# A change to a kernel

A Trainium2 kernel in Tile for eight cores. Each change is traced through the code before it is run; then its result is given, and at the end why.

## The inputs

From the reference program:

~~~python
kernel_name = 'mk_prb_d1_jaxref_r8_9ae71d'
_drawn_inputs = setup_float32
def setup_float32(seed: int=0):
    np.random.seed(seed)
    _w = jnp.asarray
    def _L0_attn_setup():
        import jax, jax.numpy as jnp
        import numpy as np
        IN_DIM = 128
        OUT_DIM = 128
        key = jax.random.key(0)
        ks = jax.random.split(key, 7)
        B, S = (4, 256)
        x = jax.random.normal(ks[0], (B, S, IN_DIM), dtype=jnp.float32)
        s = 1.0 / np.sqrt(IN_DIM)
        Wk = jax.random.uniform(ks[1], (OUT_DIM, IN_DIM), minval=-s, maxval=s, dtype=jnp.float32)
        Wq = jax.random.uniform(ks[2], (OUT_DIM, IN_DIM), minval=-s, maxval=s, dtype=jnp.float32)
        Wv = jax.random.uniform(ks[3], (OUT_DIM, IN_DIM), minval=-s, maxval=s, dtype=jnp.float32)
        bk = jax.random.uniform(ks[4], (OUT_DIM,), minval=-s, maxval=s, dtype=jnp.float32)
        bq = jax.random.uniform(ks[5], (OUT_DIM,), minval=-s, maxval=s, dtype=jnp.float32)
        bv = jax.random.uniform(ks[6], (OUT_DIM,), minval=-s, maxval=s, dtype=jnp.float32)
        return {'x': x, 'Wk': Wk, 'bk': bk, 'Wq': Wq, 'bq': bq, 'Wv': Wv, 'bv': bv}
    _L0_attn_in = _L0_attn_setup()
    def _L0_ffn_setup():
        import jax, jax.numpy as jnp
        import numpy as np
        D_MODEL = 128
        D_HIDDEN = 512
        NUM_BANKS = 16
        NUM_SELECTED = 2
        key = jax.random.key(0)
        ks = jax.random.split(key, 7)
        s = 0.02
        return {'tensor': jax.random.normal(ks[0], (4, 128, D_MODEL), dtype=jnp.float32), 'Wr': jax.random.normal(ks[1], (D_MODEL, NUM_BANKS), dtype=jnp.float32) * s, 'br': jnp.zeros((NUM_BANKS,), dtype=jnp.float32), 'W1': jax.random.normal(ks[2], (NUM_BANKS, D_MODEL, D_HIDDEN), dtype=jnp.float32) * s, 'b1': jnp.zeros((NUM_BANKS, D_HIDDEN), dtype=jnp.float32), 'W2': jax.random.normal(ks[3], (NUM_BANKS, D_HIDDEN, D_MODEL), dtype=jnp.float32) * s, 'b2': jnp.zeros((NUM_BANKS, D_MODEL), dtype=jnp.float32)}
    _L0_ffn_in = _L0_ffn_setup()
    _d = {'L0_attn_x': _L0_attn_in['x'], 'L0_attn_Wk': _L0_attn_in['Wk'], 'L0_attn_bk': _L0_attn_in['bk'], 'L0_attn_Wq': _L0_attn_in['Wq'], 'L0_attn_bq': _L0_attn_in['bq'], 'L0_attn_Wv': _L0_attn_in['Wv'], 'L0_attn_bv': _L0_attn_in['bv'], 'L0_ffn_Wr': _L0_ffn_in['Wr'], 'L0_ffn_br': _L0_ffn_in['br'], 'L0_ffn_W1': _L0_ffn_in['W1'], 'L0_ffn_b1': _L0_ffn_in['b1'], 'L0_ffn_W2': _L0_ffn_in['W2'], 'L0_ffn_b2': _L0_ffn_in['b2']}
    _x0 = _d['L0_attn_x']
    _d['L0_attn_x'] = jax.random.normal(jax.random.fold_in(jax.random.key(0), 1), (2, 1024, 128), dtype=_x0.dtype)
    del _x0
    return _d
def setup_float32(seed=0):
    import zlib
    import numpy as np
    out = dict(_drawn_inputs(seed))
    spreads = {'L0_ffn_br': (0.0, 0.617), 'L0_ffn_b1': (0.0, 0.8), 'L0_ffn_b2': (0.0, 0.621)}
    factors = {'L0_attn_bk': 64.0,
     'L0_attn_bq': 30.672,
     'L0_ffn_Wr': 3.811,
     'L0_ffn_W1': 7.095,
     'L0_ffn_W2': 5.466,
     'L0_attn_Wq': 3.09}
    for name, (base, spread) in spreads.items():
        noise = np.random.default_rng([zlib.crc32(name.encode()), seed]).standard_normal(out[name].shape)
        drawn = base * np.exp(spread * noise) if base else spread * noise
        out[name] = jnp.asarray(drawn.astype(out[name].dtype))
    for name, factor in factors.items():
        out[name] = (out[name] * factor).astype(out[name].dtype)
    return out
def setup_inputs():
    return {k: jnp.asarray(v).astype(jnp.bfloat16) for k, v in setup_float32(0).items()}
~~~

## The kernel

This version passes the check below.

~~~python
import numpy as np
from concourse import bass, mybir
BF = mybir.dt.bfloat16
F16 = mybir.dt.float16
F32 = mybir.dt.float32
I32 = mybir.dt.int32
U32 = mybir.dt.uint32
AF = mybir.ActivationFunctionType
OP = mybir.AluOpType
AX = mybir.AxisListType
ET = mybir.EngineType
NE, D, H = 16, 128, 512
W = 64
NX = 7
EPS = 1e-5
SCALE = D ** -0.5
def input_shard_spec():
    return {"L0_attn_x": ("core_a", None, None)}
def _mask_table():
    i = np.arange(128)[:, None]
    cols = np.concatenate([4 * np.arange(128) + s for s in range(4)])[None, :]
    t = np.stack([np.where(4 * i + j >= cols, 0.0, -1e30) for j in range(4)])
    return np.concatenate([t, t], 0).astype(np.float32)
class _Plan:
    LAT = 0.15
    def __init__(self, engines, banks):
        self.free, self.banks, self.ops = dict(engines), banks, []
    def add(self, opts, fn, reads=(), writes=(), at=0.0, opens=None, first=0.0):
        self.ops.append(dict(opts=opts, fn=fn, reads=tuple(reads), writes=tuple(writes), at=at, opens=opens, boost=first))
    def run(self):
        ops, n = self.ops, len(self.ops)
        pool_of = {o["writes"][0]: o["opens"] for o in ops if o["opens"]}
        deps, succ, users = [set() for _ in ops], [set() for _ in ops], {}
        lastw, readers = {}, {}
        for i, o in enumerate(ops):
            for k in o["reads"]:
                if k in lastw:
                    deps[i].add(lastw[k])
                readers.setdefault(k, []).append(i)
            for k in o["writes"]:
                if k in lastw:
                    deps[i].add(lastw[k])
                deps[i].update(j for j in readers.get(k, []) if j != i)
                lastw[k], readers[k] = i, []
            for k in set(o["reads"]) | set(o["writes"]):
                if k in pool_of:
                    users.setdefault(k, set()).add(i)
        for i in range(n):
            for j in deps[i]:
                succ[j].add(i)
        rank = [0.0] * n
        for i in reversed(range(n)):
            c = min(d for _, d in ops[i]["opts"])
            rank[i] = c + max([rank[j] + self.LAT for j in succ[i]], default=0.0)
        for i in range(n):
            rank[i] += ops[i]["boost"]
        done, on, seq = {}, {}, []
        bank = {p: [0.0] * c for p, c in self.banks.items()}
        left = {k: set(u) for k, u in users.items()}
        todo = set(range(n))
        while todo:
            best = []
            for i in todo:
                if any(j in todo for j in deps[i]):
                    continue
                o = ops[i]
                t0 = o["at"]
                if o["opens"]:
                    if not bank[o["opens"]]:
                        continue
                    t0 = max(t0, min(bank[o["opens"]]) + self.LAT)
                for e, d in o["opts"]:
                    t = max([self.free[e], t0] + [done[j] + (self.LAT if on[j] != e else 0.06) for j in deps[i]])
                    best.append((t, e, d, i))
            assert best, "no bank can be opened"
            lo = min(b[0] for b in best)
            near = [b for b in best if b[0] <= lo + 0.08]
            t, e, d, i = max(near, key=lambda b: (rank[b[3]] - b[2], -b[0]))
            o = ops[i]
            todo.discard(i)
            self.free[e] = done[i] = t + d
            on[i] = e
            seq.append((i, e))
            if o["opens"]:
                bank[o["opens"]].remove(min(bank[o["opens"]]))
            for k in set(o["reads"]) | set(o["writes"]):
                if k in left:
                    left[k].discard(i)
                    if not left[k]:
                        bank[pool_of[k]].append(max(done[j] for j in users[k]))
        self.end = max(done.values())
        for i, e in seq:
            ops[i]["fn"](e)
def kernel(tc, ins, outs):
    nc = tc.nc
    V, A, G, T = nc.vector, nc.scalar, nc.gpsimd, nc.tensor
    out = outs[0]
    x = ins["L0_attn_x"].rearrange("b s d -> (b s) d")
    import ml_dtypes
    bf = ml_dtypes.bfloat16
    mtab = nc.inline_tensor(_mask_table().astype(bf).reshape(8 * 128, 512), name="mask_table")
    eye = np.eye(128)
    tri = (np.arange(128)[:, None] >= np.arange(128)[None, :]) * 1.0
    ctab = nc.inline_tensor(np.concatenate([eye, -tri, np.tile(np.arange(NE), (128, 1))], 1).astype(bf), name="const_table")
    with tc.sbuf_pool(name="sbuf", bufs=1) as pool, tc.sbuf_pool(name="hs", bufs=4) as hpool, tc.sbuf_pool(name="wx", bufs=4) as xpool, \
            tc.psum_pool(name="psh", bufs=3) as psh, tc.psum_pool(name="psy", bufs=2) as psy, \
            tc.psum_pool(name="psa", bufs=3) as psa:
        def sb(name, shape, dt=BF):
            return pool.tile(shape, dt, name=name)
        def ps(name, shape, dt=F32):
            return psa.tile(shape, dt, name=name, tag="a")
        xb = sb("xb", [128, 2, 4, D])
        xv = x.rearrange("(s i j) d -> i s j d", s=2, j=4)
        for s in range(2):
            nc.sync.dma_start(out=xb[:, s], in_=xv[:, s])
        cst = sb("cst", [128, 256 + NE])
        nc.sync.dma_start(out=cst[:], in_=ctab[:, :])
        ident, ntri, iof = cst[:, 0:128], cst[:, 128:256], cst[:, 256:]
        wr = sb("wr", [128, NE])
        nc.sync.dma_start(out=wr[:], in_=ins["L0_ffn_Wr"][:, :])
        br = sb("br", [128, NE])
        nc.sync.dma_start(out=br[:], in_=ins["L0_ffn_br"][:].partition_broadcast(128))
        w1, w2 = sb("w1", [128, NE, H]), sb("w2", [128, NE, 4, D])
        b1, b2 = sb("b1", [128, H]), sb("b2", [NE, D])
        wq, wk, wv = sb("wq", [128, 128]), sb("wk", [128, 128]), sb("wv", [128, 128])
        bq, bv, mask = sb("bq", [128, 1]), sb("bv", [128, D]), sb("mask", [128, 512])
        def wload(e0, e1):
            es = slice(e0, e1)
            nc.sync.dma_start(out=w1[:, es, :], in_=ins["L0_ffn_W1"][es].rearrange("e d h -> d e h"))
            nc.sync.dma_start(out=w2[:, es], in_=ins["L0_ffn_W2"][es].rearrange("e (p c) m -> p e c m", c=4))
        for e in range(0, 8, 2):
            wload(e, e + 2)
        mrow = nc.sync.partition_id()
        nc.sync.dma_start(out=mask[:], in_=mtab[bass.ds(mrow * 128, 128), :])
        nc.sync.dma_start(out=wv[:], in_=ins["L0_attn_Wv"][:, :])
        nc.sync.dma_start(out=b2[:], in_=ins["L0_ffn_b2"][:, :])
        nc.sync.dma_start(out=bv[:], in_=ins["L0_attn_bv"][:].partition_broadcast(128))
        for e in range(8, 14, 2):
            wload(e, e + 2)
        wload(14, 15)
        wload(15, 16)
        order = tc.manual_schedule(engines={ET.PE, ET.Activation, ET.DVE, ET.Pool})
        order.__enter__()
        A.preload_act_table_set("natural_log_exp_and_others")
        ones = sb("ones", [128, 128])
        V.memset(ones[:], 1.0)
        nones = sb("nones", [128, 128])
        V.memset(nones[:], -1.0)
        V.memset(b1[:], 0.0)
        zrow = sb("zrow", [128, NE], F32)
        V.memset(zrow[:], 0.0)
        epst = sb("epst", [128, 1], F32)
        V.memset(epst[:], EPS)
        stf = sb("stf", [1, NE + 1], F32)
        V.memset(stf[:, 0:1], 0.0)
        xsT, YT = sb("xsT", [128, 512 + W]), sb("YT", [128, 512 + W])
        V.memset(xsT[:, 512:], 0.0)
        iota = sb("iota", [128, 512], F16)
        G.iota(iota[:], pattern=[[1, 512]], base=0, channel_multiplier=0, allow_small_or_imprecise_dtypes=True)
        G.dma_start(out=bq[:], in_=ins["L0_attn_bq"].rearrange("(p o) -> p o", o=1))
        G.dma_start(out=wq[:], in_=ins["L0_attn_Wq"][:, :])
        G.dma_start(out=wk[:], in_=ins["L0_attn_Wk"][:, :])
        G.dma_start(out=b1[0:NE, :], in_=ins["L0_ffn_b1"][:, :])
        jv = V.partition_id() & 3
        wp = psy.tile([128, 128], F32, name="wp", tag="yp")
        def warm(n):
            for _ in range(n):
                T.matmul(wp[:], ones[:], ones[:], start=True, stop=True)
        warm(20)
        mvb = sb("mvb", [128, 8, 2], F32)
        stb = sb("stb", [128, 8, 6], F32)
        def kstat(k):
            V.bn_stats(stb[:, k, :], xb[:, k // 4, k % 4, :])
        def kaggr(k):
            V.bn_aggr(mvb[:, k, :], stb[:, k, :])
        xo = sb("xo", [128, 2, D])
        mvo = sb("mvo", [128, 2, 2], F32)
        sto = sb("sto", [128, 2, 6], F32)
        own = lambda s: V.tensor_copy(xo[:, s, :], xb[:, s, bass.ds(jv, 1), :].rearrange("p o d -> p (o d)"))
        own(0)
        V.bn_stats(sto[:, 0, :], xo[:, 0, :])
        own(1)
        V.bn_aggr(mvo[:, 0, :], sto[:, 0, :])
        V.bn_stats(sto[:, 1, :], xo[:, 1, :])
        V.bn_aggr(mvo[:, 1, :], sto[:, 1, :])
        tp = ps("tp", [128, 2, 128], BF)
        T.transpose(tp[:, 0, :], xo[:, 0, :], ident)
        T.transpose(tp[:, 1, :], xo[:, 1, :], ident)
        zp = ps("zp", [128, 3, NE])
        T.matmul(zp[:, 2, :], nones[:], wr[:], start=True, stop=True)
        warm(3)
        xT = sb("xT", [128, 2, 128])
        V.tensor_copy(xT[:], tp[:])
        lnv, rso, nmo = sb("lnv", [128, 2], F32), sb("rso", [128, 2], F32), sb("nmo", [128, 2], F32)
        A.activation(lnv[:], mvo[:, :, 1], AF.Ln, bias=epst[:])
        A.activation(rso[:], lnv[:], AF.Exp, scale=-0.5)
        ncs = sb("ncs", [128, NE], F32)
        V.tensor_copy(ncs[:], zp[:, 2, :])
        for t in range(2):
            T.matmul(zp[:, t, :], xT[:, t, :], wr[:], start=True, stop=True)
        warm(30)
        zc, lg = sb("zc", [128, 2, NE], F32), sb("lg", [128, 2, NE], F32)
        m8, i8 = sb("m8", [128, 2, 8], F32), sb("i8", [128, 2, 8], U32)
        for t in range(2):
            V.scalar_tensor_tensor(zc[:, t, :], ncs[:], mvo[:, t, 0:1], zp[:, t, :], OP.mult, OP.add)
        for t in range(2):
            V.scalar_tensor_tensor(lg[:, t, :], zc[:, t, :], rso[:, t:t + 1], br[:], OP.mult, OP.add)
        for t in range(2):
            V.max(m8[:, t, :], lg[:, t, :])
        V.scalar_tensor_tensor(nmo[:], mvo[:, :, 0], -1.0, rso[:], OP.mult, OP.mult)
        for t in range(2):
            V.max_index(i8[:, t, :], m8[:, t, :], lg[:, t, :])
        xno = sb("xno", [128, 2, D])
        for t in range(2):
            A.activation(xno[:, t, :], xo[:, t, :], AF.Identity, scale=rso[:, t:t + 1], bias=nmo[:, t:t + 1])
        og, og2 = sb("og", [128, 2, 2, 2, NE]), sb("og2", [128, 2, 2, NE])
        oh = og[:, 0]
        idx_b = i8[:, :, 0:2].unsqueeze(3).to_broadcast([128, 2, 2, NE])
        iof_b = iof.unsqueeze(1).unsqueeze(1).to_broadcast([128, 2, 2, NE])
        V.tensor_tensor(oh, iof_b, idx_b, OP.is_equal)
        V.tensor_tensor(og[:, 1], iof_b, idx_b, OP.is_ge)
        nm1 = sb("nm1", [128, 2], F32)
        V.tensor_scalar(nm1[:], m8[:, :, 0], -1.0, None, OP.mult)
        V.tensor_tensor(og2[:], og[:, :, :, 0, :], og[:, :, :, 1, :], OP.add)
        mm, gg = og2[:, 0], og2[:, 1]
        cp = ps("cp", [128, 3, NE])
        for o, terms in enumerate([[(ntri, mm[:, 0, :])], [(ntri, mm[:, 1, :]), (nones[:], mm[:, 0, :])], []]):
            terms = terms + [(ones[:], gg[:, 0, :]), (ones[:], gg[:, 1, :])]
            for i, (l, r) in enumerate(terms):
                T.matmul(cp[:, o, :], l, r, start=(i == 0), stop=(i == len(terms) - 1))
        xnT, mt, cb, qT = sb("xnT", [128, 256]), sb("mt", [128, 128]), sb("cb", [128, 1], F32), sb("qT", [128, 256])
        np_ = ps("np_", [128, 2, 128], BF)
        for t in range(2):
            T.transpose(np_[:, t, :], xno[:, t, :], ident)
        mp = ps("mp", [128, 128 + 1])
        T.matmul(mp[:, 0:128], wq[:], wk[:], start=True, stop=True)
        T.matmul(mp[:, 128:129], wk[:], bq[:], start=True, stop=True)
        warm(8)
        kstat(0)
        kstat(1)
        pm, pos = sb("pm", [128, 2, 2, NE], F32), sb("pos", [128, 2, 2], F32)
        V.tensor_tensor(pm[:], oh, cp[:, 0:2, :].unsqueeze(2).to_broadcast([128, 2, 2, NE]), OP.mult)
        kaggr(0)
        V.tensor_reduce(pos[:], pm[:], AX.X, OP.add)
        V.tensor_copy(stf[:, 1:], cp[0:1, 2, :])
        sti = sb("sti", [1, NE], I32)
        ex, e2, se = sb("ex", [128, 2, NE], F32), sb("e2", [128, 2], F32), sb("se", [128, 2], F32)
        gk = sb("gk", [128, 2, 2], F32)
        for t in range(2):
            A.activation(ex[:, t, :], lg[:, t, :], AF.Exp, bias=nm1[:, t:t + 1], accum_out=se[:, t:t + 1])
            A.activation(e2[:, t:t + 1], m8[:, t, 1:2], AF.Exp, bias=nm1[:, t:t + 1])
        A.activation(xnT[:], np_[:].rearrange("p t d -> p (t d)"), AF.Copy)
        A.activation(mt[:], mp[:, 0:128], AF.Copy)
        A.activation(cb[:], mp[:, 128:129], AF.Copy)
        qp = ps("qp", [128, 256])
        T.matmul(qp[:], mt[:], xnT[:], start=True, stop=True)
        A.activation(qT[:], qp[:], AF.Identity, bias=cb[:])
        sel = sb("sel", [128, 2, 2, 512])
        XS = 304
        xsl = [slice(0, XS), slice(XS, 512)]
        xsp = [ps(f"xsp{h}", [128, xsl[h].stop - xsl[h].start]) for h in range(2)]
        for t in range(2):
            for k in range(2):
                V.tensor_scalar(sel[:, t, k, :], iota[:], pos[:, t, k:k + 1], None, OP.is_equal)
                for h in range(2):
                    T.matmul(xsp[h][:], xno[:, t, :], sel[:, t, k, xsl[h]],
                             start=(t + k == 0), stop=(t + k == 2))
        V.tensor_copy(sti[:], stf[:, 0:NE])
        _, starts = nc.values_load_multi_w_load_instructions(
            sti[0:1, :], engines=[ET.PE, ET.Activation], min_val=0, max_val=512,
            skip_runtime_bounds_check_because="starts are prefix sums of counts that add to 512")
        kaggr(1)
        kstat(2)
        A.activation(xsT[:, 0:XS], xsp[0][:], AF.Copy)
        V.tensor_copy(xsT[:, XS:512], xsp[1][:])
        P, Ac, Ve, Po = "PE", "ACT", "DVE", "POOL"
        plan = _Plan({P: 16.7, Ac: 17.0, Ve: 17.1, Po: 16.0}, {"a": 3, "hp": 3, "yp": 2})
        add = plan.add
        tl = {}
        rep_e = lambda a: a.unsqueeze(1).to_broadcast([1, NX, NE])
        rep_k = lambda a: a.unsqueeze(2).to_broadcast([1, NX, NE])
        cnt, nx, xc, xe, uu, em = [sb(n, [1, NE], F32) for n in ("cnt", "nx", "xc", "xe", "uu", "em")]
        fa, fb, fo = [sb(n, [1, NX, NE], F32) for n in ("fa", "fb", "fo")]
        ki, ks = sb("ki", [1, NX], F32), sb("ks", [1, NX], F32)
        xr, xi = sb("xr", [1, 2, NX], F32), sb("xi", [1, 3, NX], I32)
        nx2 = sb("nx2", [1, 3, NE], F32)
        G.tensor_copy(ki[:], iota[0:1, 0:NX])
        G.tensor_scalar(ks[:], ki[:], float(W), float(W - 512), OP.mult, OP.add)
        G.tensor_tensor(cnt[:], stf[:, 1:], stf[:, 0:NE], OP.subtract)
        for i in range(3):
            G.tensor_scalar(nx2[:, i, :], cnt[:], float((i + 1) * W), None, OP.is_gt)
        G.tensor_tensor(nx[:], nx2[:, 0, :], nx2[:, 1, :], OP.add)
        G.tensor_tensor(nx[:], nx[:], nx2[:, 2, :], OP.add)
        G.tensor_scalar(em[:], stf[:, 1:], float(-W - 512), None, OP.add)
        plan.free[Po] = 16.8
        def v(d, fn, r, w):
            add([(Ve, d)], lambda e: fn(), r, w)
        def g(d, fn, r, w):
            add([(Po, d)], lambda e: fn(), r, w)
        v(.082, lambda: V.tensor_tensor_scan(xc[:], nx[:], zrow[0:1, :], 0.0, OP.add, OP.add), ["nx"], ["xc"])
        v(.085, lambda: V.tensor_tensor(xe[:], xc[:], nx[:], OP.subtract), ["xc"], ["xe"])
        v(.085, lambda: V.scalar_tensor_tensor(uu[:], xe[:], -float(W), stf[:, 0:NE], OP.mult, OP.add), ["xe"], ["uu"])
        v(.185, lambda: V.tensor_tensor(fa[:], rep_e(xc[:]), rep_k(ki[:]), OP.is_gt), ["xc"], ["fa"])
        v(.185, lambda: V.tensor_tensor(fb[:], rep_e(xe[:]), rep_k(ki[:]), OP.is_gt), ["xe"], ["fb"])
        g(.33, lambda: G.tensor_tensor(fo[:], rep_e(uu[:]), rep_k(ks[:]), OP.add), ["uu"], ["fo"])
        g(.38, lambda: G.tensor_tensor(fb[:], fa[:], fb[:], OP.subtract), ["fa", "fb"], ["fb"])
        v(.185, lambda: V.tensor_tensor(fo[:], fo[:], rep_e(em[:]), OP.min), ["fo"], ["fo"])
        g(.38, lambda: G.tensor_tensor(fo[:], fo[:], fb[:], OP.mult), ["fo", "fb"], ["fo"])
        v(.185, lambda: V.tensor_reduce(xr[:, 1, :], fa[:], AX.X, OP.add), ["fa"], ["xr1"])
        v(.185, lambda: V.tensor_reduce(xr[:, 0, :], fo[:], AX.X, OP.add), ["fo"], ["xr0"])
        v(.072, lambda: V.tensor_scalar(xr[:, 1, :], xr[:, 1, :], -1.0, float(NE), OP.mult, OP.add), ["xr1"], ["xr1"])
        v(.072, lambda: V.tensor_scalar(xi[:, 0, :], xr[:, 0, :], 512.0, None, OP.add), ["xr0"], ["xi0"])
        v(.069, lambda: V.tensor_copy(xi[:, 2, 0:1], xc[:, NE - 1:NE]), ["xc"], ["xi2"])
        v(.072, lambda: V.tensor_scalar(xi[:, 1, :], xr[:, 1, :], float(NE - 1), None, OP.min), ["xr1"], ["xi1"])
        regs = {}
        def load_regs(name, row, width, top, eng):
            _, regs[name] = nc.values_load_multi_w_load_instructions(
                xi[0:1, row, 0:width], engines=[eng], min_val=0, max_val=top,
                skip_runtime_bounds_check_because="window starts are at most 512, experts are clamped, extra windows at most 7")
        add([(P, .40)], lambda e: load_regs("st_pe", 0, NX, 512, ET.PE), ["xi0"], ["st_pe"])
        add([(P, .40)], lambda e: load_regs("ex_pe", 1, NX, NE - 1, ET.PE), ["xi1"], ["ex_pe"])
        add([(Ac, .40)], lambda e: load_regs("st_act", 0, NX, 512, ET.Activation), ["xi0"], ["st_act"])
        add([(Ve, .40)], lambda e: load_regs("ex_dve", 1, NX, NE - 1, ET.DVE), ["xi1"], ["ex_dve"])
        w1v = w1[:].rearrange("p e (q c) -> p e c q", c=4)
        b1v = b1[:].rearrange("e (q c) -> e c q", c=4)
        cur = add
        def copy_cost(a, d):
            return [(Ac, a), (Ve, d)]
        def copy(e, dst, src):
            if e == Ac:
                A.activation(dst, src, AF.Copy)
            else:
                V.tensor_copy(dst, src)
        def window(i, w1c, w2c, hot, start_pe, start_act, at1=0.0, at2=0.0, need=(), need2=()):
            def hid(e):
                t = tl["h", i] = psh.tile([128, 4, W], F32, name="hp")
                sl = bass.ds(start_pe(), W)
                for c in range(4):
                    T.matmul(t[:, c, :], w1c(c), xsT[:, sl], start=True, stop=False)
                    T.matmul(t[:, c, :], b1v[:, c, :], hot(), start=False, stop=True)
            def relu(e):
                t = tl["s", i] = hpool.tile([128, 4, W], BF, name="hsb")
                if e == Ac:
                    A.activation(t[:], tl["h", i][:], AF.Relu)
                else:
                    V.tensor_scalar(t[:], tl["h", i][:], 0.0, None, OP.max)
            def project(e):
                t = tl["y", i] = psy.tile([128, 128], F32, name="yp")
                for c in range(4):
                    T.matmul(t[:, 0:W], w2c(c), tl["s", i][:, c, :], start=(c == 0), stop=(c == 3))
            def store(e):
                A.activation(YT[:, bass.ds(start_act(), W)], tl["y", i][:, 0:W], AF.Copy)
            cur([(P, .265)], hid, need, [("h", i)], at=at1, opens="hp")
            cur([(Ac, .264), (Ve, .331)], relu, [("h", i)], [("s", i)])
            cur([(P, .133)], project, [("s", i), *need2], [("y", i)], at=at2, opens="yp")
            cur([(Ac, .104)], store, [("y", i), *need2], ["YT"])
        def first(e):
            pair = e // 2
            at = 13.9 + 1.57 * pair + (0.75 if pair >= 4 else 0.0) + (0.0 if e < 14 else -0.3 + 0.4 * (e - 14))
            window(e, lambda c: w1v[:, e, c, :], lambda c: w2[:, e, c, :],
                   lambda: ident[:, e:e + 1].to_broadcast([128, W]), lambda: starts[e], lambda: starts[e], at, at + 0.9)
        got = {}
        def fetch(k):
            p, q = xpool.tile([128, H], BF, name="wx1"), xpool.tile([128, 4, D], BF, name="wx2")
            V.tensor_copy(p[:], w1[:, bass.ds(regs["ex_dve"][k], 1), :].rearrange("p o h -> p (o h)"))
            V.tensor_copy(q[:], w2[:, bass.ds(regs["ex_dve"][k], 1)].rearrange("p o c m -> p (o c) m"))
            got[k] = p[:].rearrange("p (q c) -> p c q", c=4), q
        def extra(k):
            cur([(Ve, .41)], lambda e: fetch(k), ["ex_dve"], [("wx", k)], at=26.5)
            window(NE + k, lambda c: got[k][0][:, c, :], lambda c: got[k][1][:, c, :],
                   lambda: ident[:, bass.ds(regs["ex_pe"][k], 1)].to_broadcast([128, W]),
                   lambda: regs["st_pe"][k], lambda: regs["st_act"][k], need=["st_pe", "ex_pe", ("wx", k)], need2=["st_act"])
        lnb, rsb, nmb = sb("lnb", [128, 8], F32), sb("rsb", [128, 8], F32), sb("nmb", [128, 8], F32)
        xk, xkT = sb("xk", [128, 8, D]), sb("xkT", [128, 8, 128])
        wvT, acc, uT = sb("wvT", [128, 128]), sb("acc", [128, 2, D], F32), sb("uT", [128, 256])
        pT, rinv = sb("pT", [128, 8, 256]), sb("rinv", [128, 2], F32)
        gate, gT = sb("gate", [128, 2, NE]), sb("gT", [NE, 2, 128])
        dg, WT, gw = sb("dg", [128, 2, 2, 128]), sb("WT", [128, 4, 256]), sb("gw", [128, 2, 2, NE])
        v(.075, lambda: kaggr(2), [], ["mv2"])
        for k in range(3, 8):
            v(.202, lambda k=k: kstat(k), [], [f"bs{k}"])
            v(.075, lambda k=k: kaggr(k), [f"bs{k}"], [f"mv{k}"])
        add([(Ac, .193)], lambda e: A.activation(lnb[:], mvb[:, :, 1], AF.Ln, bias=epst[:]), [f"mv{k}" for k in range(2, 8)], ["lnb"])
        add([(Ac, .24)], lambda e: A.activation(rsb[:], lnb[:], AF.Exp, scale=-0.5), ["lnb"], ["rsb"])
        v(.077, lambda: V.scalar_tensor_tensor(nmb[:], mvb[:, :, 0], -1.0, rsb[:], OP.mult, OP.mult), ["rsb"], ["nmb"])
        for k in range(8):
            add([(Ve, .223), (Po, .421)], lambda e, k=k: (V if e == Ve else G).tensor_scalar(
                xk[:, k, :], xb[:, k // 4, k % 4, :], rsb[:, k:k + 1], nmb[:, k:k + 1], OP.mult, OP.add),
                ["nmb"], [f"xk{k}"])
        def transposes(key, n, src, dtype=BF):
            def fn(e):
                t = tl[key] = ps(key, [128, n, 128], dtype)
                for k in range(n):
                    T.transpose(t[:, k, :], src(k), ident)
            return fn
        for h in range(2):
            add([(P, .264)], transposes(f"kp{h}", 4, lambda k, h=h: xk[:, 4 * h + k, :]),
                [f"xk{4 * h + k}" for k in range(4)], [f"kp{h}"], opens="a")
            add(copy_cost(.478, .331), lambda e, h=h: copy(e, xkT[:, 4 * h:4 * h + 4], tl[f"kp{h}"][:]), [f"kp{h}"], [f"xkT{h}"])
        mx = [sb(f"mx{t}", [128, 2], F32) for t in range(2)]
        sm = [sb(f"sm{t}", [128, 2], F32) for t in range(2)]
        nmx = [sb(f"nmx{t}", [128, 1], F32) for t in range(2)]
        prob = [sb(f"prob{t}", [128, 4 * t + 4, 128]) for t in range(2)]
        def score(t, hh):
            def fn(e):
                p = tl["sp", t, hh] = ps(f"sp{t}{hh}", [128, 512])
                T.matmul(p[:], qT[:, t * 128:(t + 1) * 128], xkT[:, 4 * hh:4 * hh + 4, :], start=True, stop=(hh != t))
                if hh == t:
                    T.matmul(p[:], ident, mask[:], start=False, stop=True)
            key = ("sp", t, hh)
            add([(P, .264 * (1 + (hh == t)))], fn, [f"xkT{hh}"], [key], at=17.5, opens="a")
            add([(Ve, .598)], lambda e: V.tensor_reduce(mx[t][:, hh:hh + 1], tl[key][:], AX.X, OP.max), [key], [("mx", t, hh)])
        def row_max(t):
            if t:
                v(.069, lambda: V.tensor_tensor(mx[t][:, 0:1], mx[t][:, 0:1], mx[t][:, 1:2], OP.max),
                  [("mx", t, 1)], [("mx", t, 0)])
            v(.069, lambda: V.tensor_scalar(nmx[t][:], mx[t][:, 0:1], -SCALE, None, OP.mult), [("mx", t, 0)], [("nmx", t)])
            for hh in range(t + 1):
                add([(Ac, .664)], lambda e, hh=hh: A.activation(
                    prob[t][:, 4 * hh:4 * hh + 4, :], tl["sp", t, hh][:], AF.Exp, bias=nmx[t][:], scale=SCALE,
                    accum_out=sm[t][:, hh:hh + 1]), [("sp", t, hh), ("nmx", t)], [("prob", t, hh)])
                add([(P, .264)], transposes(f"pp{t}{hh}", 4, lambda k, hh=hh: prob[t][:, 4 * hh + k, :]),
                    [("prob", t, hh)], [f"pp{t}{hh}"], opens="a")
                add(copy_cost(.478, .331), lambda e, hh=hh: copy(
                    e, pT[:, 4 * hh:4 * hh + 4, t * 128:(t + 1) * 128], tl[f"pp{t}{hh}"][:]), [f"pp{t}{hh}"], [("pT", t, hh)])
            if t:
                v(.069, lambda: V.tensor_tensor(sm[t][:, 0:1], sm[t][:, 0:1], sm[t][:, 1:2], OP.add),
                  [("prob", t, 0), ("prob", t, 1)], [("sm", t)])
            v(.075, lambda: V.reciprocal(rinv[:, t:t + 1], sm[t][:, 0:1]), [("prob", t, 0), ("sm", t)], [("rinv", t)])
        def context(t):
            sl = slice(t * 128, (t + 1) * 128)
            nk = 4 * (t + 1)
            def fn(e):
                p = tl["up", t] = ps(f"up{t}", [128, 128])
                for k in range(nk):
                    T.matmul(p[:], xk[:, k, :], pT[:, k, sl], start=(k == 0), stop=(k == nk - 1))
            def fn2(e):
                p = tl["ap", t] = ps(f"ap{t}", [128, D])
                T.matmul(p[:], uT[:, sl], wvT[:], start=True, stop=True)
            add([(P, .066 * nk)], fn, [("pT", t, hh) for hh in range(t + 1)], [("up", t)], opens="a")
            add(copy_cost(.158, .198), lambda e: copy(e, uT[:, sl], tl["up", t][:]), [("up", t)], [("uT", t)])
            add([(P, .066)], fn2, [("uT", t), "wvT"], [("ap", t)], opens="a")
            v(.263, lambda: V.scalar_tensor_tensor(acc[:, t, :], tl["ap", t][:], rinv[:, t:t + 1], acc[:, t, :], OP.mult, OP.add),
              [("ap", t), ("rinv", t), "acc"], [("acc", t)])
        for t in range(2):
            for hh in range(t + 1):
                score(t, hh)
            row_max(t)
        add([(P, .066)], transposes("vp", 1, lambda k: wv[:]), [], ["vp"], at=21.0, opens="a")
        add(copy_cost(.158, .131), lambda e: copy(e, wvT[:], tl["vp"][:].rearrange("p o d -> p (o d)")), ["vp"], ["wvT"])
        add([(Po, .623)], lambda e: G.tensor_tensor(acc[:], xo[:], bv[:].unsqueeze(1).to_broadcast([128, 2, D]), OP.add),
            [], ["acc"], at=21.5)
        for t in range(2):
            context(t)
        v(.081, lambda: V.reciprocal(gk[:, :, 0], se[:]), [], ["gk0"])
        v(.071, lambda: V.tensor_tensor(gk[:, :, 1], e2[:], gk[:, :, 0], OP.mult), ["gk0"], ["gk1"])
        g(.25, lambda: G.tensor_tensor(gw[:], oh, gk[:].unsqueeze(3).to_broadcast([128, 2, 2, NE]), OP.mult), ["gk1"], ["gw"])
        g(.20, lambda: G.tensor_tensor(gate[:], gw[:, :, 0, :], gw[:, :, 1, :], OP.add), ["gw"], ["gate"])
        def gate_t(e):
            t = tl["gp"] = ps("gp", [NE, 2, 128], BF)
            for i in range(2):
                T.transpose(t[:, i, :], gate[:, i, :], ident)
        add([(P, .132)], gate_t, ["gate"], ["gp"], opens="a")
        add(copy_cost(.264, .198), lambda e: copy(e, gT[:], tl["gp"][:]), ["gp"], ["gT"])
        for t in range(2):
            for k in range(2):
                add([(Ve, .163), (Po, .574)], lambda e, t=t, k=k: (V if e == Ve else G).tensor_scalar(
                    dg[:, t, k, :], ident, gk[:, t, k:k + 1], None, OP.mult), ["gk1"], [("dg", t, k)])
        for hh in range(2):
            def fn(e, hh=hh):
                t_ = tl["wt", hh] = ps(f"wtp{hh}", [128, 2, 2, 128])
                for s2 in range(2):
                    s = 2 * hh + s2
                    for t in range(2):
                        for k in range(2):
                            T.matmul(t_[:, s2, t, :], sel[:, t, k, s * 128:(s + 1) * 128], dg[:, t, k, :],
                                     start=(k == 0), stop=(k == 1))
            add([(P, .53)], fn, [("dg", t, k) for t in range(2) for k in range(2)], [("wt", hh)], opens="a")
            add(copy_cost(.478, .598), lambda e, hh=hh: copy(
                e, WT[:, 2 * hh:2 * hh + 2, :], tl["wt", hh][:].rearrange("p a t k -> p a (t k)")), [("wt", hh)], [("WT", hh)])
        for e in range(NE):
            first(e)
        for k in range(4):
            extra(k)
        plan.run()
        def more(ks):
            sub = _Plan({P: 0.0, Ac: 0.0, Ve: 0.0, Po: 0.0}, {"a": 3, "hp": 3, "yp": 2})
            nonlocal cur
            cur = sub.add
            for k in ks:
                if k in got:
                    window(NE + k, lambda c, k=k: got[k][0][:, c, :], lambda c, k=k: got[k][1][:, c, :],
                           lambda k=k: ident[:, bass.ds(regs["ex_pe"][k], 1)].to_broadcast([128, W]),
                           lambda k=k: regs["st_pe"][k], lambda k=k: regs["st_act"][k])
                else:
                    extra(k)
            sub.run()
        _, (nxr,) = nc.values_load_multi_w_load_instructions(
            xi[0:1, 2, 0:1], engines=[ET.PE, ET.Activation, ET.DVE], min_val=0, max_val=NX,
            skip_runtime_bounds_check_because="at most 7 windows beyond the first ones hold 512 slots")
        with tc.If(nxr > 4):
            more([4, 5, 6])
        Y = sb("Y", [128, 4, D])
        for h in range(2):
            yq = ps(f"yq{h}", [128, 2, D], BF)
            for s in range(2):
                T.transpose(yq[:, s, :], YT[:, (2 * h + s) * 128:(2 * h + s + 1) * 128], ident)
            if h:
                V.tensor_copy(Y[:, 2:4], yq[:])
            else:
                A.activation(Y[:, 0:2], yq[:], AF.Copy)
        po = [psh.tile([128, D], F32, name=f"po{t}", tag="hp") for t in range(2)]
        for t in range(2):
            T.matmul(po[t][:], gT[:, t, :], b2[:], start=True, stop=False)
        for s in range(4):
            for t in range(2):
                T.matmul(po[t][:], WT[:, s, t * 128:(t + 1) * 128], Y[:, s, :], start=False, stop=(s == 3))
        order.__exit__(None, None, None)
        mine = pool.tile([128, 2, D], BF, name="mine")
        ev = [pool.tile([128, 8, D], BF, name=f"ev{t}") for t in range(2)]
        with tc.collective(replica_groups=[list(range(8))], shared_outs=[ev[0][:], ev[1][:]], sems=2) as cc:
            for t in range(2):
                V.tensor_tensor(mine[:, t, :], po[t][:], acc[:, t, :], OP.add)
                cc.remote_dma_broadcast_einops(ev[t][:], mine[:, t, :], remote_sem=cc.sems[t], repeat="R p f -> S p R f")
            for t in range(2):
                cc.wait_inc(cc.sems[t], 16, acquire=[ev[t][:]])
        ov = out.rearrange("b (s i j) d -> s i b j d", s=2, j=4)
        for t in range(2):
            nc.sync.dma_start(out=ov[t], in_=ev[t][:].rearrange("p (b j) d -> p b j d", b=2))
~~~

## The check

Each version is built for the chip and then run in the instruction-level simulator with its race detector on. The run must end, and the outputs must be finite and agree with the reference within bounds. A version can fail by a data race, a semaphore race, a deadlock, NaN or inf, wrong values, a read of memory that it has not written, or a refusal by the build. The simulator fills memory that was never written with NaN and refuses most reads of bytes that still belong to an earlier tile. Tile gives a tile its slot at its first write; tiles of one tag take their slots in the order in which the code first writes them, while other ready work may be reordered; a deadlock over slots is found when the kernel is built.

## Change 1, to the kernel above

~~~diff
--- before.py
+++ after.py
@@ -72,7 +72,7 @@
                 for e, d in o["opts"]:
                     t = max([self.free[e], t0] + [done[j] + (self.LAT if on[j] != e else 0.06) for j in deps[i]])
                     best.append((t, e, d, i))
-            assert best, "no bank can be opened"
+            assert best, ("no bank can be opened", [ops[i]["writes"] for i in todo], bank, left)
             lo = min(b[0] for b in best)
             near = [b for b in best if b[0] <= lo + 0.08]
             t, e, d, i = max(near, key=lambda b: (rank[b[3]] - b[2], -b[0]))
@@ -282,7 +282,7 @@
         cnt, nx, xc, xe, uu, em = [sb(n, [1, NE], F32) for n in ("cnt", "nx", "xc", "xe", "uu", "em")]
         fa, fb, fo = [sb(n, [1, NX, NE], F32) for n in ("fa", "fb", "fo")]
         ki, ks = sb("ki", [1, NX], F32), sb("ks", [1, NX], F32)
-        xr, xi = sb("xr", [1, 2, NX], F32), sb("xi", [1, 3, NX], I32)
+        xr, xi = sb("xr", [1, 2, NX], F32), sb("xi", [1, 2 * NX + 1], I32)
         nx2 = sb("nx2", [1, 3, NE], F32)
         G.tensor_copy(ki[:], iota[0:1, 0:NX])
         G.tensor_scalar(ks[:], ki[:], float(W), float(W - 512), OP.mult, OP.add)
@@ -309,18 +309,20 @@
         v(.185, lambda: V.tensor_reduce(xr[:, 1, :], fa[:], AX.X, OP.add), ["fa"], ["xr1"])
         v(.185, lambda: V.tensor_reduce(xr[:, 0, :], fo[:], AX.X, OP.add), ["fo"], ["xr0"])
         v(.072, lambda: V.tensor_scalar(xr[:, 1, :], xr[:, 1, :], -1.0, float(NE), OP.mult, OP.add), ["xr1"], ["xr1"])
-        v(.072, lambda: V.tensor_scalar(xi[:, 0, :], xr[:, 0, :], 512.0, None, OP.add), ["xr0"], ["xi0"])
-        v(.069, lambda: V.tensor_copy(xi[:, 2, 0:1], xc[:, NE - 1:NE]), ["xc"], ["xi2"])
-        v(.072, lambda: V.tensor_scalar(xi[:, 1, :], xr[:, 1, :], float(NE - 1), None, OP.min), ["xr1"], ["xi1"])
+        v(.072, lambda: V.tensor_scalar(xi[:, 0:2 * NX:2], xr[:, 0, :], 512.0, None, OP.add), ["xr0"], ["xi0"])
+        v(.069, lambda: V.tensor_copy(xi[:, 2 * NX:], xc[:, NE - 1:NE]), ["xc"], ["xi2"])
+        v(.072, lambda: V.tensor_scalar(xi[:, 1:2 * NX:2], xr[:, 1, :], float(NE - 1), None, OP.min), ["xr1"], ["xi1"])
         regs = {}
-        def load_regs(name, row, width, top, eng):
-            _, regs[name] = nc.values_load_multi_w_load_instructions(
-                xi[0:1, row, 0:width], engines=[eng], min_val=0, max_val=top,
-                skip_runtime_bounds_check_because="window starts are at most 512, experts are clamped, extra windows at most 7")
-        add([(P, .40)], lambda e: load_regs("st_pe", 0, NX, 512, ET.PE), ["xi0"], ["st_pe"])
-        add([(P, .40)], lambda e: load_regs("ex_pe", 1, NX, NE - 1, ET.PE), ["xi1"], ["ex_pe"])
-        add([(Ac, .40)], lambda e: load_regs("st_act", 0, NX, 512, ET.Activation), ["xi0"], ["st_act"])
-        add([(Ve, .40)], lambda e: load_regs("ex_dve", 1, NX, NE - 1, ET.DVE), ["xi1"], ["ex_dve"])
+        def load_regs(name, k0, k1, eng):
+            _, vals = nc.values_load_multi_w_load_instructions(
+                xi[0:1, 2 * k0:2 * k1], engines=[eng], min_val=0, max_val=512,
+                skip_runtime_bounds_check_because="window starts are at most 512 and experts at most 15")
+            for k in range(k0, k1):
+                regs["st_" + name, k], regs["ex_" + name, k] = vals[2 * (k - k0)], vals[2 * (k - k0) + 1]
+        XK = 4
+        add([(P, .40)], lambda e: load_regs("pe", 0, XK, ET.PE), ["xi0", "xi1"], ["rpe"])
+        add([(Ac, .40)], lambda e: load_regs("act", 0, XK, ET.Activation), ["xi0", "xi1"], ["ract"])
+        add([(Ve, .40)], lambda e: load_regs("dve", 0, XK, ET.DVE), ["xi0", "xi1"], ["rdve"])
         w1v = w1[:].rearrange("p e (q c) -> p e c q", c=4)
         b1v = b1[:].rearrange("e (q c) -> e c q", c=4)
         cur = add
@@ -331,16 +333,28 @@
                 A.activation(dst, src, AF.Copy)
             else:
                 V.tensor_copy(dst, src)
+        VB = {2, 5, 8, 10, 12, 14}
+        bT = sb("bT", [128, 4, NE], F32)
+        def bias_t(e):
+            t = tl["bT"] = ps("bTp", [128, 4, NE])
+            for c in range(4):
+                T.matmul(t[:, c, :], b1v[:, c, :], ident[:, 0:NE], start=True, stop=True)
+        add([(P, .06)], bias_t, [], ["bTp"], opens="a")
+        v(.13, lambda: V.tensor_copy(bT[:], tl["bT"][:]), ["bTp"], ["bT"])
         def window(i, w1c, w2c, hot, start_pe, start_act, at1=0.0, at2=0.0, need=(), need2=()):
             def hid(e):
                 t = tl["h", i] = psh.tile([128, 4, W], F32, name="hp")
                 sl = bass.ds(start_pe(), W)
                 for c in range(4):
-                    T.matmul(t[:, c, :], w1c(c), xsT[:, sl], start=True, stop=False)
-                    T.matmul(t[:, c, :], b1v[:, c, :], hot(), start=False, stop=True)
+                    T.matmul(t[:, c, :], w1c(c), xsT[:, sl], start=True, stop=i in VB)
+                    if i not in VB:
+                        T.matmul(t[:, c, :], b1v[:, c, :], hot(), start=False, stop=True)
             def relu(e):
                 t = tl["s", i] = hpool.tile([128, 4, W], BF, name="hsb")
-                if e == Ac:
+                if i in VB:
+                    V.tensor_tensor(t[:], tl["h", i][:], bT[:, :, i].unsqueeze(2).to_broadcast([128, 4, W]), OP.add)
+                    V.tensor_scalar(t[:], t[:], 0.0, None, OP.max)
+                elif e == Ac:
                     A.activation(t[:], tl["h", i][:], AF.Relu)
                 else:
                     V.tensor_scalar(t[:], tl["h", i][:], 0.0, None, OP.max)
@@ -350,8 +364,11 @@
                     T.matmul(t[:, 0:W], w2c(c), tl["s", i][:, c, :], start=(c == 0), stop=(c == 3))
             def store(e):
                 A.activation(YT[:, bass.ds(start_act(), W)], tl["y", i][:, 0:W], AF.Copy)
-            cur([(P, .265)], hid, need, [("h", i)], at=at1, opens="hp")
-            cur([(Ac, .264), (Ve, .331)], relu, [("h", i)], [("s", i)])
+            cur([(P, .133 if i in VB else .265)], hid, need, [("h", i)], at=at1, opens="hp")
+            if i in VB:
+                cur([(Ve, .52)], relu, [("h", i), "bT"], [("s", i)])
+            else:
+                cur([(Ac, .264), (Ve, .331)], relu, [("h", i)], [("s", i)])
             cur([(P, .133)], project, [("s", i), *need2], [("y", i)], at=at2, opens="yp")
             cur([(Ac, .104)], store, [("y", i), *need2], ["YT"])
         def first(e):
@@ -362,14 +379,14 @@
         got = {}
         def fetch(k):
             p, q = xpool.tile([128, H], BF, name="wx1"), xpool.tile([128, 4, D], BF, name="wx2")
-            V.tensor_copy(p[:], w1[:, bass.ds(regs["ex_dve"][k], 1), :].rearrange("p o h -> p (o h)"))
-            V.tensor_copy(q[:], w2[:, bass.ds(regs["ex_dve"][k], 1)].rearrange("p o c m -> p (o c) m"))
+            V.tensor_copy(p[:], w1[:, bass.ds(regs["ex_dve", k], 1), :].rearrange("p o h -> p (o h)"))
+            V.tensor_copy(q[:], w2[:, bass.ds(regs["ex_dve", k], 1)].rearrange("p o c m -> p (o c) m"))
             got[k] = p[:].rearrange("p (q c) -> p c q", c=4), q
         def extra(k):
-            cur([(Ve, .41)], lambda e: fetch(k), ["ex_dve"], [("wx", k)], at=26.5)
+            cur([(Ve, .41)], lambda e: fetch(k), ["rdve"], [("wx", k)], at=26.5)
             window(NE + k, lambda c: got[k][0][:, c, :], lambda c: got[k][1][:, c, :],
-                   lambda: ident[:, bass.ds(regs["ex_pe"][k], 1)].to_broadcast([128, W]),
-                   lambda: regs["st_pe"][k], lambda: regs["st_act"][k], need=["st_pe", "ex_pe", ("wx", k)], need2=["st_act"])
+                   lambda: ident[:, bass.ds(regs["ex_pe", k], 1)].to_broadcast([128, W]),
+                   lambda: regs["st_pe", k], lambda: regs["st_act", k], need=["rpe", ("wx", k)], need2=["ract"])
         lnb, rsb, nmb = sb("lnb", [128, 8], F32), sb("rsb", [128, 8], F32), sb("nmb", [128, 8], F32)
         xk, xkT = sb("xk", [128, 8, D]), sb("xkT", [128, 8, 128])
         wvT, acc, uT = sb("wvT", [128, 128]), sb("acc", [128, 2, D], F32), sb("uT", [128, 256])
@@ -488,18 +505,15 @@
             nonlocal cur
             cur = sub.add
             for k in ks:
-                if k in got:
-                    window(NE + k, lambda c, k=k: got[k][0][:, c, :], lambda c, k=k: got[k][1][:, c, :],
-                           lambda k=k: ident[:, bass.ds(regs["ex_pe"][k], 1)].to_broadcast([128, W]),
-                           lambda k=k: regs["st_pe"][k], lambda k=k: regs["st_act"][k])
-                else:
-                    extra(k)
+                extra(k)
             sub.run()
         _, (nxr,) = nc.values_load_multi_w_load_instructions(
-            xi[0:1, 2, 0:1], engines=[ET.PE, ET.Activation, ET.DVE], min_val=0, max_val=NX,
+            xi[0:1, 2 * NX:], engines=[ET.PE, ET.Activation, ET.DVE], min_val=0, max_val=NX,
             skip_runtime_bounds_check_because="at most 7 windows beyond the first ones hold 512 slots")
-        with tc.If(nxr > 4):
-            more([4, 5, 6])
+        with tc.If(nxr > XK):
+            for name, eng in (("pe", ET.PE), ("act", ET.Activation), ("dve", ET.DVE)):
+                load_regs(name, XK, NX, eng)
+            more(range(XK, NX))
         Y = sb("Y", [128, 4, D])
         for h in range(2):
             yq = ps(f"yq{h}", [128, 2, D], BF)
~~~

### Trace

1. The hunks, in order.
   - The assert in `_Plan.run` gets a longer message.
   - `xi` goes from [1,3,7] to [1,15], with starts in even columns, experts in odd columns and the count in column 14.
   - `load_regs` reads pairs on PE, ACT and DVE, with XK = 4.
   - A `bT` tile and a `bTp` PSUM tile (tag "a") are new.
   - The windows in `VB = {2,5,8,10,12,14}` drop the bias matmul. Their relu becomes two DVE instructions, with DVE as the only option at .52.
   - `fetch`, `extra` and `more` use the new keys. The loads for windows 4..6 move inside `tc.If`.

2. `xi` layout. `0:14:2` names columns 0,2,..,12 and `1:14:2` names 1,3,..,13, seven each, matching `xr`. `2*NX:` is column 14. The plan loads read "xi0" and "xi1", so both writers come first. Loads 0..7 give k = 0..3, and loads 8..13 give k = 4..6 inside the If. Key `("ex_pe", k)` is built from `"ex_" + name`, so the names match. Every column has its writer before the read.

3. Do experts declared with `max_val=512` leave the 16 rows of `w1`? The written value is still clamped by `float(NE - 1), None, OP.min`, so no runtime access leaves the tensor. How the builder uses the looser declared range is not printed, and no finding rests on it.

4. `bT` values. The stationary operand `b1v[:, c, :]` is 128 experts (rows past 16 zeroed by `V.memset(b1[:], 0.0)`) by 128 q; the moving operand is 16 identity columns. The output is `b1[e, 4q+c]`, the same value the hot matmul added. `bTp` is 4*16*4 = 256 bytes, one bank. Each of its four matmuls is a whole group, so a later start clears bits only; the Trainium skill's PSUM page says data stays.

5. VB relu operands. `tensor_tensor` takes one PSUM input and one SBUF input, the allowed maximum of one from PSUM. The in-place `tensor_scalar` has exactly coincident input and output, and Tile orders the pair. For VB each matmul has start and stop both true, and the c slices are disjoint. The arithmetic is sound.

6. Can the plan still finish its list? `run` requires `assert best`: some ready op must exist that needs no bank or can get one. "yp" has 2 banks, each released only once both project and store are scheduled. Every store lists "YT" as a write, so `deps[i].add(lastw[k])` chains store i behind store i-1. Question: can two later projects take both "yp" banks before an earlier project? If so, their stores need the earlier store, which needs the earlier project, which needs a bank. No other op could release one.

7. In the old code every relu could use ACT or DVE, and windows advanced nearly in order. Now VB relus wait for DVE alone, while neighbouring windows use ACT. Selection is by earliest start within .08, then `rank - d`; nothing orders project i before project i+1.

8. Run by hand, PE from 16.7: `bias_t` to 16.76, hid0 to 17.03, hid2 to 17.16 (its score is .002 above hid1's), hid1 to 17.42. DVE starts at 17.1. The `kstat` chain ranks about 7.6, through LayerNorm, scores, softmax and context, against about 5.65 for the `bT` copy. The five kstats and six kaggrs therefore fill DVE to 18.56. Then come xc to 18.64, the bT copy to 18.77 and xe to 18.86, where relu2 and fa are ready before uu. relu2 starts at 18.86 at the earliest and then ends at 19.38.

9. ACT meanwhile: relu0 17.18, relu1 17.57, relu3 18.14, lnb 18.71, rsb 18.96, relu4 19.20 to 19.47. Project3 takes a yp bank at 18.82. Project4 is ready at 19.62. Project2 is ready at 19.53 if relu2 went at 18.86, before project4 and with higher rank, so it would win. But relu2 ties with fa and fb at about 4.855. If both go first, project2 is too late and project4 closes the pool. Window 2 is a near thing and does not decide the matter.

10. Window 5, assuming window 2 squeezes through. hid5 was opened at 18.12, also .002 ahead of hid4. relu5 scores about 4.1 on DVE. nmb is ready at 19.35, and the eight `xk` ops after it rank above 5, shared by DVE (.223) and a slower Pool (.421); fa, fb and the xkT copies and score reductions follow, mostly ahead of relu5. relu5 starts near 20.9 or later, so project5 is after 21.5.

11. Windows 6 and 7 are not in VB. Their hids (at 18.61) get hp banks near 19.6 to 19.7 as relu4 and relu2 finish, and run to about 20.3. ACT does relu6 near 20.15 and relu7 near 20.45. Their at2 is 19.51, so project6 is at about 20.6 and project7 at about 20.9. Stores 2, 3 and 4 have released yp by then, so projects 6 and 7 take both banks. Stores 6 and 7 wait for store 5, store 5 for project5, and project5 finds `bank["yp"]` empty, so it hits `continue`. When the rest drains, `best` is empty and the assert fires.

12. The other pools. An "a" bank holding `bTp` is released by a copy that needs no further bank. "hp" is released by relu, which needs only `bT`. Neither starves. In `more` no index is in VB, and the relus there may use either engine.

13. Weighing. Layout, bias arithmetic and operand rules hold. The planner's inversion on "yp" against the in-order YT chain is deterministic and met while the kernel is being built, before any instruction runs. The timing at window 2 is close, but window 5 has a margin of over half a microsecond, and 8, 10, 12 and 14 repeat the pattern. The forecast is that the kernel's own check, "no bank can be opened", stops the build; no emitted program exists to hang.

Verdict before the run: the build refuses it (chance of passing: 13 in 100).

### Result

The version was refused by the build.

~~~text
AssertionError: ('no bank can be opened', [(('y', 8),), ('YT',), ('YT',), (('y', 10),), ('YT',), ('YT',), (('y', 12),), ('YT',), (('y', 13),), ('YT',), (('y', 14),), ('YT',), (('y', 15),), ('YT',), (('y', 16),), ('YT',), (('y', 17),), ('YT',), (('y', 18),), ('YT',), (('y', 19),), ('YT',)], {'a': [31.937999999999985, 32.051999999999985, 32.41899999999998], 'hp': [29.84099999999999, 30.028999999999982, 30.420999999999992], 'yp': []}, {'bTp': set(), 'kp0': set(), 'kp1': set(), ('sp', 0, 0): set(), 'pp00': set(), ('sp', 1, 0): set(), ('sp', 1, 1): set(), 'pp10': set(), 'pp11': set(), 'vp': set(), ('up', 0): set(), ('ap', 0): set(), ('up', 1): set(), ('ap', 1): set(), 'gp': set(), ('wt', 0): set(), ('wt', 1): set(), ('h', 0): set(), ('y', 0): set(), ('h', 1): set(), ('y', 1): set(), ('h', 2): set(), ('y', 2): set(), ('h', 3): set(), ('y', 3): set(), ('h', 4): set(), ('y', 4): set(), ('h', 5):
~~~

## Trying a fix

Step 6 has the fault; step 11 applied it to window 5. The printed list leaves `('y', 8)` and `('y', 10)` unplanned but not 9 and 11: those hold both "yp" banks behind store 8. Ordered projects are needed, with hids ordered and relus bounded by the four `hsb` slots.

~~~diff
--- before.py
+++ after.py
@@ -365,10 +365,10 @@
             def store(e):
                 A.activation(YT[:, bass.ds(start_act(), W)], tl["y", i][:, 0:W], AF.Copy)
-            cur([(P, .133 if i in VB else .265)], hid, need, [("h", i)], at=at1, opens="hp")
+            cur([(P, .133 if i in VB else .265)], hid, need, [("h", i), "hid_order"], at=at1, opens="hp")
             if i in VB:
-                cur([(Ve, .52)], relu, [("h", i), "bT"], [("s", i)])
+                cur([(Ve, .52)], relu, [("h", i), "bT", ("projected", i - 4)], [("s", i)])
             else:
-                cur([(Ac, .264), (Ve, .331)], relu, [("h", i)], [("s", i)])
-            cur([(P, .133)], project, [("s", i), *need2], [("y", i)], at=at2, opens="yp")
+                cur([(Ac, .264), (Ve, .331)], relu, [("h", i), ("projected", i - 4)], [("s", i)])
+            cur([(P, .133)], project, [("s", i), *need2], [("y", i), "project_order", ("projected", i)], at=at2, opens="yp")
             cur([(Ac, .104)], store, [("y", i), *need2], ["YT"])
         def first(e):
~~~

Projects now open "yp" in the order of the `YT` stores, so each held bank can drain. At most windows p+1 to p+4 hold `hsb` tiles, and ordered hids prevent starvation on "hp". The new keys are not first writes, so no bank's users change. The remaining risk is code the assertion hid: expert registers declared up to 512 index 16 experts, which the builder may refuse, and register loads now sit inside `tc.If`. Chance of passing: 71 in 100.

The patched version was refused by the build.

~~~text
IndexError: For AP AP { tensor: Py(0x7f739b9a25c0), offset: Int(0), ap: BoxedI64Pairs([[8192, 128], [512, 16], [1, 512]]), const_val: None, runtime_checks: RuntimeChecks(None), dep_tracking_offset: None }, index DynSlice(start=RuntimeValue(val=RegisterHandles(handles=(RegisterHandle(name="DVE_tmp_load_xi_401_729", engine=DVE),)), min_val=0, max_val=512, guaranteed_mod_val=0, out_of_modulus=1), size=1, step=1), with start_max=512, for dimension 1 is out of range [0, 16). This range may be overly conservative - you can refine it with nc.s_assert_within/ge/le()
~~~

### A second try, on top of the first

The first fault is gone: planning ended and its functions ran. The message shows a second one that the assertion hid. Its access pattern `[512, 16], [1, 512]` on a row of 8192 is `w1`, indexed in `fetch` by a DVE register loaded from `xi`, with `start_max=512` against [0, 16). The change's `load_regs` declares `max_val=512` for the whole mixed row, so odd entries lose the old `NE - 1` bound although the written experts are clamped to 15. `w2` in `fetch` and the 128-column `ident` in `extra` have the same slip. A repair must give every expert value its bound. Masking with `NE - 1` where `regs` is filled mends all three, keeps the paired load, and leaves 0 to 15 unchanged; `V.partition_id() & 3` already bounds a slice this way.

~~~diff
--- before.py
+++ after.py
@@ -319,5 +319,5 @@
                 skip_runtime_bounds_check_because="window starts are at most 512 and experts at most 15")
             for k in range(k0, k1):
-                regs["st_" + name, k], regs["ex_" + name, k] = vals[2 * (k - k0)], vals[2 * (k - k0) + 1]
+                regs["st_" + name, k], regs["ex_" + name, k] = vals[2 * (k - k0)], vals[2 * (k - k0) + 1] & (NE - 1)
         XK = 4
         add([(P, .40)], lambda e: load_regs("pe", 0, XK, ET.PE), ["xi0", "xi1"], ["rpe"])
~~~

The mask is the power-of-two form that the kernel already uses on `jv`, so the range of each expert index should become 0 to 15, inside both weight tensors and `ident`. Starts keep 512, and 512 + 64 fits the 576 columns of `xsT` and `YT`. The risks are how the mask treats a loaded value, extra registers on PE, and the loads inside `tc.If`, which the build has not yet reached. Chance of passing: 77 in 100.

The patched version passed the check.

The pass confirms that the patched version builds and agrees with the reference (it was not run on a chip). The patch cures both faults for the check and keeps the paired loads, but adds more order than the first message calls for. That message calls only for ordered projects. "hids ordered and relus bounded" is not shown to be needed, and it gives up freedom for later windows to run ahead. The mask changes no index, because the written experts are already clamped to 15. It only restores a bound that the builder can see.

## Why change 1 failed

Two rules of `_Plan.run` decide the first fault. A bank returns only when all its users are scheduled (`if not left[k]`), and the common "YT" write chains the stores in window order, while nothing ordered the projects. Before the change the planner had the same banks and chain, but every relu could take ACT or DVE, and its greedy schedule completed; no rule protected it. DVE-only relus likely let later windows overtake.

The second fault has its own rule: the builder tests an indexed dimension against the range declared for the register, not against the value that the kernel writes. A single declared range for mixed starts and experts must admit the largest start, so it is too wide for an expert index. Before the change, experts were loaded apart from the starts, with `NE - 1` as their top.

On a chip. The build refuses this version, so no program exists and nothing reaches a chip.

The trace in hindsight. Steps 6 and 7 decided it: the "yp" inversion against the "YT" chain, with DVE-only relus. The place is wrong. Step 11 says "project5 finds `bank["yp"]` empty", but the message has projects and stores 0 to 7 all scheduled. Step 13's "window 5 has a margin of over half a microsecond" falls with it; its remark that 8 and 10 repeat the pattern fits. At least one of the times that steps 10 and 11 give for projects 5, 6 and 7 is therefore wrong, and the message does not show which. Step 12 is confirmed by three free banks each in "a" and "hp".

Step 3 rightly found the written expert clamped, but left open how the builder uses `max_val=512`. The second run answers that: the declared range alone is enough for a refusal. Steps 2 and 4 fit the pass of the patched version, which keeps the new `xi` layout and the `bT` bias.

To carry over. When a change restricts some operations in a greedy bank planner to one engine, check whether later openers can take every bank while the operations that release them are chained behind an earlier opener. When it merges register loads, check the declared range of each value against every dimension that it indexes.
